# A change to a kernel

A Trainium2 kernel in Tile for eight cores. Each change is traced through the code before it is run; then its result is given, and at the end why.

## The inputs

From the reference program:

~~~python
kernel_name = 'mk_seq_preln_d1_jaxref_r4_21166e'
_drawn_inputs = setup_float32
def setup_float32(seed: int=0):
    np.random.seed(seed)
    _w = jnp.asarray
    def _L0_attn_setup():
        import jax, jax.numpy as jnp
        import numpy as np
        N_EMBED = 512
        N_HEAD = 16
        HEAD_DIM = N_EMBED // N_HEAD
        BATCH, SEQ = (2, 512)
        def _rotate_half(t):
            d = t.shape[-1] // 2
            x1, x2 = (t[..., :d], t[..., d:])
            return jnp.concatenate([-x2, x1], axis=-1)
        key = jax.random.key(0)
        k1, k2, k3 = jax.random.split(key, 3)
        x = jax.random.normal(k1, (BATCH, SEQ, N_EMBED), dtype=jnp.float32)
        w_attn = jax.random.normal(k2, (N_EMBED, (N_HEAD + 2) * HEAD_DIM), dtype=jnp.float32) * N_EMBED ** (-0.5)
        w_out = jax.random.normal(k3, (N_EMBED, N_EMBED), dtype=jnp.float32) * N_EMBED ** (-0.5)
        return {'x': x, 'w_attn': w_attn, 'w_out': w_out}
    _L0_attn_in = _L0_attn_setup()
    def _L0_ffn_setup():
        import jax, jax.numpy as jnp
        import numpy as np
        SEQ, BS, D, F, E = (256, 2, 512, 512, 8)
        key = jax.random.key(0)
        ks = jax.random.split(key, 8)
        s = 0.02
        return {'hidden_states': jax.random.normal(ks[0], (SEQ, BS, D), jnp.float32), 'router_w': jax.random.normal(ks[1], (D, E), jnp.float32) * s, 'gate_w': jax.random.normal(ks[2], (E, D, F), jnp.float32) * s, 'up_w': jax.random.normal(ks[3], (E, D, F), jnp.float32) * s, 'down_w': jax.random.normal(ks[4], (E, F, D), jnp.float32) * s, 'shared_gate_w': jax.random.normal(ks[5], (D, F), jnp.float32) * s, 'shared_up_w': jax.random.normal(ks[6], (D, F), jnp.float32) * s, 'shared_down_w': jax.random.normal(ks[7], (F, D), jnp.float32) * s}
    _L0_ffn_in = _L0_ffn_setup()
    _d = {'L0_attn_x': _L0_attn_in['x'], 'L0_attn_w_attn': _L0_attn_in['w_attn'], 'L0_attn_w_out': _L0_attn_in['w_out'], 'L0_ffn_router_w': _L0_ffn_in['router_w'], 'L0_ffn_gate_w': _L0_ffn_in['gate_w'], 'L0_ffn_up_w': _L0_ffn_in['up_w'], 'L0_ffn_down_w': _L0_ffn_in['down_w'], 'L0_ffn_shared_gate_w': _L0_ffn_in['shared_gate_w'], 'L0_ffn_shared_up_w': _L0_ffn_in['shared_up_w'], 'L0_ffn_shared_down_w': _L0_ffn_in['shared_down_w']}
    _x0 = _d['L0_attn_x']
    _d['L0_attn_x'] = jax.random.normal(jax.random.fold_in(jax.random.key(0), 1), (8, 512, 512), dtype=_x0.dtype)
    del _x0
    return _d
def setup_float32(seed=0):
    import zlib
    import numpy as np
    out = dict(_drawn_inputs(seed))
    spreads = {}
    factors = {'L0_ffn_router_w': 2.862,
     'L0_ffn_gate_w': 2.704,
     'L0_ffn_up_w': 2.676,
     'L0_ffn_down_w': 2.676}
    for name, (base, spread) in spreads.items():
        noise = np.random.default_rng([zlib.crc32(name.encode()), seed]).standard_normal(out[name].shape)
        drawn = base * np.exp(spread * noise) if base else spread * noise
        out[name] = jnp.asarray(drawn.astype(out[name].dtype))
    for name, factor in factors.items():
        out[name] = (out[name] * factor).astype(out[name].dtype)
    return out
def setup_inputs():
    return {k: jnp.asarray(v).astype(jnp.bfloat16) for k, v in setup_float32(0).items()}
~~~

## The kernel

This version passes the check below. Parts that the changes do not touch are left out, as marked.

~~~python
import contextlib
import ml_dtypes
import numpy as np
import concourse.bass as bass
import concourse.tile as tile
from concourse import mybir
from concourse.libnrt import PhysicalAddress, get_dma_mask_from_physical, logical_to_physical_core_id
BF = mybir.dt.bfloat16
F32 = mybir.dt.float32
I32 = mybir.dt.int32
I16 = mybir.dt.int16
ACT = mybir.ActivationFunctionType
ALU = mybir.AluOpType
AX = mybir.AxisListType
ENG = mybir.EngineType
# ... lines 16 to 24 stand in the diff
EPS = 1e-5
ROUNDS = (512 + CAP - 1) // CAP
BIG = 4096.0
def input_shard_spec():
    return {"L0_attn_x": (("core_a", "core_b", "hbm"), None, None)}
def _consts():
    bf = ml_dtypes.bfloat16
    pos = (10000.0 ** ((-2.0 * np.arange(0, HD, 2, dtype=np.float32) - 1.0) / HD)).astype(np.float32)
    ang = np.arange(512, dtype=np.float32)[:, None] * pos[None, :]
    cos, sin = np.cos(ang).T, np.sin(ang).T
    cosT = np.tile(cos, (8, 1))
    sinT = np.tile(np.concatenate([-sin, sin], 0), (4, 1))
    trig = np.concatenate([cosT, sinT], 1).astype(np.float32)
    ident = np.eye(128)
    tri = np.triu(np.ones((128, 128)), 1)
    ones = np.ones((128, 128))
    sel = np.zeros((128, 5, 32))
# ... lines 42 to 45 left out
    msk = np.zeros((128, 128))
    msk[:, [0, 1, 32, 33]] = 1.0
    base = np.tile(CAP * np.arange(8.0) / 128, (128, 1))
    mats = np.concatenate([ident, tri, ones, sel.reshape(128, 160), msk, base], axis=1).astype(bf)
    w8 = np.tile(np.tile(8.0 - np.arange(8), 4)[None, :], (128, 1))
    part = np.arange(128.0)[:, None] + 128 * np.arange(8.0)[None, :]
# ... lines 52 to 60 stand in the diff
    out = outs[0]
    trigc, matsc, f32c, slotc = _consts()
    trig_d = nc.inline_tensor(trigc, name="trigc")
# ... lines 64 to 70 stand in the diff
        fc32 = cp.tile([128, f32c.shape[1]], F32, name="fc32")
        sl16 = cp.tile([128, NSLOT], I16, name="sl16")
        wo = wp.tile([128, 4, 512], BF, name="wo")
        wr = wp.tile([128, 4, 8], BF, name="wr")
        wsg, wsu, wsd = (wp.tile([128, 4, 512], BF, name=n) for n in ("wsg", "wsu", "wsd"))
        weg, weu, wed = ([wp.tile([128, 4, 512], BF, name=f"{n}{e}") for e in range(m)] for n, m in (("weg", NE), ("weu", NE), ("wed", EARLY)))
        ident, tri, ones = (mt[:, 128 * i : 128 * (i + 1)] for i in range(3))
        sel = mt[:, 384:544].rearrange("p (c m) -> p c m", m=32)
        msk = mt[:, 544:672]
        base128 = mt[:, 672:680]
        ident32 = fc32[:, 0:128]
        w8 = fc32[:, 128:160].rearrange("p (t e) -> p t e", e=8)
        partid = fc32[:, 160:168]
# ... lines 84 to 97 stand in the diff
        slotrow = rrow[:].bitcast(I16)[:, 0:512]
        flag = kp.tile([1, 1], F32, name="flag")
        bad = kp.tile([1, 1], I32, name="bad")
# ... lines 101 to 106 stand in the diff
        xg = kp.tile([128, 4, NSLOT], BF, name="xg")
        def outproj(tb, pw):
            tsl = slice(tb * 128, tb * 128 + 128)
            for c in range(4):
                nc.tensor.matmul(pw, lhsT=attnT[:, c, tsl], rhs=wo[:, c, :], start=c == 0, stop=False)
            nc.tensor.matmul(pw, lhsT=ident, rhs=x_sb[:, tb, :], start=False, stop=True)
        def ln2_stats(pw, sp):
# ... lines 114 to 116 left out
            nc.vector.bn_stats(out=st[:], in_=pw)
            nc.vector.bn_aggr(out=mv[:], in_=st[:])
            nc.vector.tensor_scalar(out=rs[:], in0=mv[:, 1:2], scalar1=EPS, scalar2=None, op0=ALU.add)
            nc.gpsimd.tensor_tensor(out=rs[:], in0=rs[:], in1=mhalf4[:, 0:1], op=ALU.pow)
            return mv, rs
        def ln2_shift(mv, rs, sp):
            nm = sp.tile([128, 1], F32, name="nm")
            nc.gpsimd.tensor_scalar(out=nm[:], in0=mv[:, 0:1], scalar1=rs[:], scalar2=-1.0, op0=ALU.mult, op1=ALU.mult)
            return nm
        def ln2_norm(src, mv, rs, sp):
            n2f = sp.tile([128, 512], F32, name="t1")
            nc.vector.tensor_scalar(out=n2f[:], in0=src, scalar1=mv[:, 0:1], scalar2=rs[:], op0=ALU.subtract, op1=ALU.mult)
            return n2f
        def ln2(tb, pw, sp):
            mv, rs = ln2_stats(pw, sp)
            nc.vector.tensor_copy(out=x1[:, tb, :], in_=pw)
            n2f = ln2_norm(x1[:, tb, :], mv, rs, sp)
            nc.gpsimd.tensor_copy(out=n2[:, 0, tb, :], in_=n2f[:])
            nc.gpsimd.tensor_tensor(out=n2[:, 1, tb, :], in0=n2f[:], in1=n2[:, 0, tb, :], op=ALU.subtract)
        def transp(tb, hl, pt, act):
            for dc in range(4):
                nc.tensor.transpose(pt[:, dc, :], n2[:, hl, tb, dc * 128 : (dc + 1) * 128], ident)
            if act:
                nc.scalar.copy(out=n2T[:, hl, :, tb * 128 : tb * 128 + 128], in_=pt[:])
            else:
                nc.vector.tensor_copy(out=n2T[:, hl, :, tb * 128 : tb * 128 + 128], in_=pt[:])
        def shared_gu_mm(qh, fc, p, parts=(0, 1)):
            hsl = slice(qh * 256, qh * 256 + 256)
            for i in parts:
# ... lines 146 to 166 stand in the diff
        def route_a(pl, sp, ties):
            mxl = sp.tile([128, 4], F32, name="mxl", bufs=1)
            nc.vector.reduce_max(out=mxl[:], in_=pl[:], axis=AX.X)
            nc.scalar.activation(out=sc[:], in_=mxl[:], func=ACT.Tanh, scale=0.5)
            mxb = mxl[:].unsqueeze(2).broadcast_to([128, 4, 8])
            if ties:
                eq = sp.tile([128, 4, 8], F32, name="eq", bufs=1)
                nc.vector.tensor_tensor(out=eq[:], in0=pl[:], in1=mxb, op=ALU.is_equal)
                nc.vector.tensor_tensor(out=eq[:], in0=eq[:], in1=w8, op=ALU.mult)
                em = sp.tile([128, 4], F32, name="em", bufs=1)
                nc.vector.reduce_max(out=em[:], in_=eq[:], axis=AX.X)
                nc.vector.tensor_tensor(out=oh[:], in0=em[:].unsqueeze(2).broadcast_to([128, 4, 8]), in1=w8, op=ALU.is_equal)
# ... lines 179 to 184 stand in the diff
                    nc.tensor.matmul(ppos[:, tb, :], lhsT=ones, rhs=base128, start=True, stop=False)
                for t2 in range(tb):
                    nc.tensor.matmul(ppos[:, tb, :], lhsT=ones, rhs=oh[:, t2, :], start=t2 == 0 and not base, stop=False)
                nc.tensor.matmul(ppos[:, tb, :], lhsT=tri, rhs=oh[:, tb, :], start=tb == 0 and not base, stop=True)
        def slots_fast(ppos, sp):
            t1 = sp.tile([128, 4, 8], F32, name="rt1", bufs=1)
            nc.vector.tensor_tensor(out=t1[:], in0=ppos[:], in1=oh[:], op=ALU.mult)
# ... lines 192 to 205 stand in the diff
                nc.scalar.activation(out=xs[:, tb, :], in_=n2[:, 0, tb, :], func=ACT.Copy, scale=sc[:, tb : tb + 1])
        def build_g():
            for h in range(2):
# ... lines 209 to 246 stand in the diff
                nc.sync.dma_start(out=t[:], in_=ins[f"L0_ffn_shared_{k}_w"][:, :].rearrange("(c p) n -> p c n", p=128))
            nc.sync.dma_start(out=wr[:], in_=ins["L0_ffn_router_w"][:, :].rearrange("(c p) n -> p c n", p=128))
            nc.sync.dma_start(out=sl16[:], in_=slot_d[:, :])
            for e in range(NE):
                for t, k in ((weg, "gate"), (weu, "up")):
                    nc.sync.dma_start(out=t[e][:], in_=ins[f"L0_ffn_{k}_w"][e, :, :].rearrange("(c p) n -> p c n", p=128))
            for e in range(EARLY):
# ... lines 254 to 260 stand in the diff
                return pr.tile([128, 2, 512], F32, name="ps")
            wa = ap.tile([128, 4, 576], BF, name="wa")
            trig = ap.tile([128, 1024], F32, name="trig")
            xv = x[0, :, :].rearrange("(t p) d -> p t d", p=128)
# ... lines 265 to 270 left out
            nc.sync.dma_start(out=fc32[:], in_=f32_d[:, :])
            nc.sync.dma_start(out=trig[:], in_=trig_d[:, :])
            load_rest()
# ... lines 274 to 279 stand in the diff
                pw = ps_tile()
                nc.tensor.matmul(pw[:, 0, :], lhsT=wu[:, 0:128], rhs=wu[:], start=True, stop=True)
            xT = ap.tile([128, 4, 512], BF, name="xT")
            wk4 = ap.tile([128, 2, 4, 128], BF, name="wk4")
            c4 = ap.tile([128, 576], BF, name="c4")
            ck4 = ap.tile([128, 2, 128], BF, name="ck4")
            m4 = ap.tile([128, 512], BF, name="m4")
# ... lines 287 to 290 left out
            mm4 = ap.tile([128, 4, 128], BF, name="mm4")
            nc.vector.memset(mm4[:], 0.0)
            for tb in range(4):
                pt = pr.tile([128, 4, 128], BF, name="ps")
                for dc in range(4):
                    nc.tensor.transpose(pt[:, dc, :], x_sb[:, tb, dc * 128 : (dc + 1) * 128], ident)
                nc.scalar.copy(out=xT[:, :, tb * 128 : (tb + 1) * 128], in_=pt[:])
# ... lines 298 to 300 left out
            nc.vector.tensor_scalar(out=mm4[:, :, 0], in0=mv4[:, :, 0], scalar1=-1.0, scalar2=None, op0=ALU.mult)
            nc.vector.scalar_tensor_tensor(out=mm4[:, :, 1], in0=mv4[:, :, 0], scalar=-1.0, in1=mm4[:, :, 0], op0=ALU.mult, op1=ALU.subtract)
            nc.vector.tensor_copy(out=mm4[:, :, 32:34], in_=mm4[:, :, 0:2])
            nc.gpsimd.tensor_copy(out=wk4[:, 0, :, :].rearrange("p c (r d) -> p c r d", r=4), in_=wa[:, :, 512:544].unsqueeze(2).broadcast_to([128, 4, 4, 32]))
# ... lines 305 to 314 left out
            for j, sl in ((1, slice(512, 576)), (0, slice(0, 512))):
                pc = ps_tile()[:, 0, 0 : sl.stop - sl.start]
# ... lines 317 to 337 left out
                p = pp.tile([128, 512], F32, name="pm")
                proj(c, 0, p[:, 0:256], qh * 256, 256)
                return p[:, 0:256]
            def rope_el(c, qh, p):
                sl = slice(qh * 256, qh * 256 + 256)
                t1 = sp.tile([128, 512], F32, name="t1")
                t2 = sp.tile([128, 512], F32, name="t2")
# ... lines 345 to 358 left out
            t1 = sp.tile([128, 512], F32, name="t1")
            t2 = sp.tile([128, 512], F32, name="t2")
            H = (slice(0, 256), slice(256, 512))
            u1 = sp.tile([128, 512], F32, name="t1")
            u2 = sp.tile([128, 512], F32, name="t2")
# ... lines 364 to 387 left out
            def scores(u):
                qh, c, kp = u
# ... lines 390 to 438 left out
            def post_out(tb):
                pw = pp.tile([128, 512], F32, name="pm")
# ... lines 441 to 448 left out
                p = pp.tile([128, 512], F32, name="pm")[:].bitcast(BF).rearrange("p (a c n) -> p a c n", a=2, c=4)
# ... lines 450 to 453 left out
            def shared_gu(qh, fc):
                p = pp.tile([128, 2, 256], F32, name="pm")
                shared_gu_mm(qh, fc, p)
                shared_gu_act(qh, fc, p, sp)
            for i, c, qh in ((0, 1, 0), (1, 2, 0), (3, 3, 0), (4, 0, 1), (5, 1, 1), (7, 2, 1), (8, 3, 1)):
                at(i, lambda c=c, qh=qh: rope(c, qh))
# ... lines 460 to 465 left out
            at(13, lambda: check_max(pp.tile([128, 512], F32, name="pm")[:]))
# ... lines 467 to 469 left out
            units = [(qh, c, kp) for qh in range(2) for c in range(4) for kp in range(2)]
            for i, u in enumerate(units):
# ... lines 472 to 477 left out
                for f in fill.get(i, ()):
                    f()
                if 0 < i <= 8 and i % 2 == 0:
# ... lines 481 to 489 stand in the diff
            half = [b.bitcast(BF)[:, 0:512].rearrange("p (c n) -> p c n", c=4) for b in bank]
            small = [b[:, 0:32].rearrange("p (t e) -> p t e", e=8) for b in bank]
            shared_gu_mm(0, 0, pair[0])
            pv_tr(1, 3, (0,), True)
            pv_tr(1, 3, (1,))
            shared_gu_act(0, 0, pair[0], sp)
            outproj(2, bank[4])
            s2 = ln2_stats(bank[4], sp)
            d2 = ln2_shift(*s2, sp)
            outproj(3, bank[5])
            s3 = ln2_stats(bank[5], sp)
            d3 = ln2_shift(*s3, sp)
            shared_gu_mm(0, 1, pair[1])
            shared_gu_mm(0, 2, pair[2])
            pl = small[6]
            logits(pl, 0)
            logits(pl, 1)
            f2 = ln2_norm(bank[4], *s2, sp)
            nc.scalar.activation(out=n2[:, 0, 2, :], in_=bank[4], func=ACT.Identity, scale=s2[1][:], bias=d2[:])
            nc.gpsimd.tensor_tensor(out=n2[:, 1, 2, :], in0=f2[:], in1=n2[:, 0, 2, :], op=ALU.subtract)
            f3 = ln2_norm(bank[5], *s3, sp)
            nc.scalar.activation(out=n2[:, 0, 3, :], in_=bank[5], func=ACT.Identity, scale=s3[1][:], bias=d3[:])
            nc.vector.tensor_tensor(out=n2[:, 1, 3, :], in0=f3[:], in1=n2[:, 0, 3, :], op=ALU.subtract)
            transp(2, 0, half[0], True)
            shared_gu_mm(0, 3, pair[3], (0,))
            transp(3, 0, half[7], True)
# ... lines 516 to 528 stand in the diff
                shared_gu_act(0, fc, pair[fc], sp, ths[fc - 1])
            for tb in (2, 3):
# ... lines 531 to 592 stand in the diff
            def arm_root(arm):
                lo = arm.logical - arm.logical % 8
                return [PhysicalAddress.from_phys(logical_to_physical_core_id(lo + r, arm.node_id_4), node_id=arm.node_id_4) for r in range(8)]
            def finish(cc):
                for arm in tc.SwitchCoreId([ENG.Pool, ENG.SP], n=256):
                    me = arm.logical % 8
                    peers = arm_root(arm)
                    root = peers[0]
                    if me:
                        for k, (dh, tb) in enumerate(chunks):
                            dsl = slice(dh * 256, dh * 256 + 256)
                            cc.remote_dma(rv[:, me - 1, tb, dsl], ob[:, tb, dsl], remote_sem=cc.sems[k], pid=root.pnc, routing_id=root.rid, dma_engine_mask=get_dma_mask_from_physical(arm.pa.phys, root.phys))
                    else:
                        cc.wait_entry_barrier(synchronizes=[rv[:]])
                        inc = sum(get_dma_mask_from_physical(p.phys, root.phys).bit_count() for p in peers[1:])
                        for k, (dh, tb) in enumerate(chunks):
# ... lines 609 to 630 stand in the diff
                                for qb in range(4):
                                    qsl = slice(qb * 128, qb * 128 + 128)
                                    p1 = pp.tile([128, 512], F32, name="pm")
                                    nc.tensor.matmul(p1[:], lhsT=qk[r, c, qsl], rhs=qk[r, 4, :], start=True, stop=True, tile_position=(h * 32, 0))
                                    m = sp.tile([128, 1], F32, name="m")
# ... lines 636 to 652 stand in the diff
                                        nc.tensor.matmul(po[r, :], lhsT=vt[:, kb, 0:32], rhs=ptS[:, kb, :], start=kb == 0, stop=kb == 3, tile_position=(0, h * 32))
                                    nc.vector.tensor_copy(out=attnT[r, c, qsl], in_=po[r, :])
                        for tb in range(4):
                            pw = pp.tile([128, 512], F32, name="pm")
                            outproj(tb, pw[:])
                            ln2(tb, pw[:], sp)
                            for hl in range(2):
                                transp(tb, hl, pp.tile([128, 4, 128], BF, name="pm"), False)
                        for qh in range(2):
                            for fc in range(4):
# ... lines 663 to 672 stand in the diff
                        route_a(pl, sp, True)
                        ppos = pp.tile([128, 4, 8], F32, name="ptt")
# ... lines 675 to 701 stand in the diff
~~~

## The check

Each version is built for the chip and then run in the instruction-level simulator with its race detector on. The run must end, and the outputs must be finite and agree with the reference within bounds. A version can fail by a data race, a semaphore race, a deadlock, NaN or inf, wrong values, a read of memory that it has not written, or a refusal by the build. The simulator fills memory that was never written with NaN and refuses most reads of bytes that still belong to an earlier tile. Tile gives a tile its slot at its first write; tiles of one tag take their slots in the order in which the code first writes them, while other ready work may be reordered; a deadlock over slots is found when the kernel is built. The race detector takes semaphore waits and drains, with what follows from them, as order. Queue order serves between TensorE's matmuls and transposes, except in the row-tile case below; on another engine it does not order a compute instruction's write after an earlier compute instruction's read, whatever the distance. It also counts as data races, when nothing orders them, two engines on one PSUM bank and 32-partition quadrant, reads included; two matmuls from different row tiles of one tiling mode into one bank and quadrant; and two Pool instructions in which different Q7 cores both read or both write the same 16 partitions, the cores being counted from each operand's start partition. A wait on an engine's compute instruction covers its earlier compute instructions. Most reads of SBUF or PSUM bytes last written under another tensor's name are refused, padding included.

## Change 1, to the kernel above

~~~diff
--- before.py
+++ after.py
@@ -16,9 +16,8 @@
 PSUM = bass.MemoryType.PSUM
 HD = 32
 NE = 8
-CAP = 96
+CAP = 128
 NSLOT = NE * CAP
-NK = NSLOT // 128
 EARLY = 1
 SCALE = HD ** -0.5
 SAFE = 70.0
@@ -52,9 +51,24 @@
     ab = np.zeros((128, 2))
     ab[[0, 2], 0] = ab[[1, 3], 1] = 1.0
     base = np.tile(np.tile(CAP * np.arange(8.0), 4)[None, :], (128, 1))
-    f32 = np.concatenate([ident, w8, part, ab, np.full((128, 4), EPS), np.full((128, 4), -0.5), base], axis=1).astype(np.float32)
+    f32 = np.concatenate([ident, w8, part, ab, np.full((128, 4), EPS), np.full((128, 4), -0.5), base, np.ones((128, 8))], axis=1).astype(np.float32)
     slots = np.tile(np.arange(NSLOT)[None, :], (128, 1)).astype(np.int16)
     return trig, mats, f32, slots
+class Banks:
+    def __init__(self, banks, **names):
+        self.banks, self.names, self.turn = banks, names, {}
+    def tile(self, shape, dtype, name, bufs=None):
+        i = self.turn[name] = self.turn.get(name, -1) + 1
+        b = self.banks[self.names[name][i % len(self.names[name])]]
+        if dtype != F32:
+            b = b.bitcast(dtype)
+        n = int(np.prod(shape[1:]))
+        b = b[:, 0:n]
+        if len(shape) == 3:
+            b = b.rearrange("p (a n) -> p a n", a=shape[1])
+        if len(shape) == 4:
+            b = b.rearrange("p (a b n) -> p a b n", a=shape[1], b=shape[2])
+        return b
 def kernel(tc, ins, outs):
     nc = tc.nc
     x = ins["L0_attn_x"]
@@ -64,7 +78,7 @@
     mats_d = nc.inline_tensor(matsc, name="matsc")
     f32_d = nc.inline_tensor(f32c, name="f32c")
     slot_d = nc.inline_tensor(slotc, name="slotc")
-    with tc.tile_pool(name="const", bufs=1) as cp, tc.tile_pool(name="wts", bufs=1) as wp, tc.tile_pool(name="keep", bufs=1) as kp:
+    with tc.tile_pool(name="const", bufs=1) as cp, tc.tile_pool(name="wts", bufs=1) as wp, tc.tile_pool(name="keep", bufs=1) as kp, contextlib.ExitStack() as outer:
         hx = cp.tile([128, 8, 512], BF, name="hx")
         x_sb, hs = hx[:, 0:4, :], hx[:, 4:8, :]
         mt = cp.tile([128, matsc.shape[1]], BF, name="mt")
@@ -84,14 +98,15 @@
         mA, mB = fc32[:, 168:169], fc32[:, 169:170]
         eps4, mhalf4 = fc32[:, 170:174], fc32[:, 174:178]
         base = fc32[:, 178:210].rearrange("p (t e) -> p t e", e=8)
+        ones8 = fc32[:, 210:218]
         x1 = cp.tile([128, 4, 512], F32, name="x1")
         n2 = cp.tile([128, 2, 4, 512], BF, name="n2")
         n2T = cp.tile([128, 2, 4, 512], BF, name="n2T")
         ob, xs = n2[:, 0, :, :], n2[:, 1, :, :]
-        y = n2T[:].rearrange("p a b n -> p (a b) n")[:, 0:NK, :]
+        y = n2T[:, 0, :, :]
         qa = kp.tile([128, 9, 512], BF, name="qa")
         qk, attnT = qa[:, 0:5, :], qa[:, 5:9, :]
-        S = qa[:, 0:NK, :]
+        S, yT = qa[:, 0:4, :], qa[:].rearrange("p a n -> p (a n)")[:, 2048:4608].rearrange("p (a n) -> p a n", a=4)
         vt = kp.tile([128, 4, 33], BF, name="vt")
         rstd = kp.tile([128, 4], F32, name="rstd")
         rrow = kp.tile([128, 512], F32, name="rrow")
@@ -101,6 +116,10 @@
         sc = kp.tile([128, 4], F32, name="sc")
         slot = kp.tile([128, 4], F32, name="slot")
         rk = kp.tile([128, 4, 8], F32, name="rk")
+        first = kp.tile([128, 9], F32, name="first")
+        nums = kp.tile([1, 16], I32, name="nums")
+        dense = kp.tile([128, 2, 4], BF, name="dense")
+        ohw = kp.tile([128, 4, 8], BF, name="ohw")
         oh = kp.tile([128, 4, 8], BF, name="oh")
         G = kp.tile([128, 4, NSLOT], BF, name="G")
         he = G[:].rearrange("p a n -> p (a n)").rearrange("p (e f s) -> p e f s", e=NE, f=4)
@@ -146,21 +165,16 @@
                 w = (wsg, wsu)[i]
                 for dc in range(4):
                     nc.tensor.matmul(p[:, i, :], lhsT=w[:, dc, fc * 128 : (fc + 1) * 128], rhs=n2T[:, 0, dc, hsl], start=dc == 0, stop=dc == 3)
-        def shared_gu_tanh(p, sp):
-            th = sp.tile([128, 256], F32, name="th")
-            nc.scalar.activation(out=th[:], in_=p[:, 0, :], func=ACT.Tanh, scale=0.5)
-            return th
-        def shared_gu_act(qh, fc, p, sp, th=None):
-            hsl = slice(qh * 256, qh * 256 + 256)
-            th = th or shared_gu_tanh(p, sp)
-            ga = sp.tile([128, 256], F32, name="ga")
-            nc.vector.scalar_tensor_tensor(out=ga[:], in0=th[:], scalar=1.0, in1=p[:, 0, :], op0=ALU.add, op1=ALU.mult)
-            nc.vector.scalar_tensor_tensor(out=hs[:, fc, hsl], in0=ga[:], scalar=0.5, in1=p[:, 1, :], op0=ALU.mult, op1=ALU.mult)
-        def shared_down(tb, dsl, pd, start=True):
+        def shared_gu_silu(p, sp):
+            g = sp.tile([128, 256], F32, name="g")
+            nc.scalar.activation(out=g[:], in_=p[:, 0, :], func=ACT.Silu)
+            return g
+        def shared_gu_act(qh, fc, p, sp, g=None):
+            g = g or shared_gu_silu(p, sp)
+            nc.vector.tensor_tensor(out=hs[:, fc, qh * 256 : qh * 256 + 256], in0=g[:], in1=p[:, 1, :], op=ALU.mult)
+        def shared_down(tb, dsl, pd):
             for fc in range(4):
-                nc.tensor.matmul(pd, lhsT=hs[:, fc, tb * 128 : tb * 128 + 128], rhs=wsd[:, fc, dsl], start=start and fc == 0, stop=fc == 3)
-        def shared_add(tb, dsl, pd):
-            nc.vector.tensor_tensor(out=x1[:, tb, dsl], in0=pd, in1=x1[:, tb, dsl], op=ALU.add)
+                nc.tensor.matmul(pd, lhsT=hs[:, fc, tb * 128 : tb * 128 + 128], rhs=wsd[:, fc, dsl], start=fc == 0, stop=False)
         def logits(pl, tb):
             for i in range(8):
                 nc.tensor.matmul(pl[:, tb, :], lhsT=n2T[:, i // 4, i % 4, tb * 128 : (tb + 1) * 128], rhs=wr[:, i % 4, :], start=i == 0, stop=i == 7)
@@ -179,6 +193,9 @@
             else:
                 nc.vector.tensor_tensor(out=oh[:], in0=pl[:], in1=mxb, op=ALU.is_equal)
             nc.vector.tensor_scalar(out=sc[:], in0=sc[:], scalar1=0.5, scalar2=0.5, op0=ALU.mult, op1=ALU.add)
+        def counts(pc, oh):
+            for tb in range(4):
+                nc.tensor.matmul(pc, lhsT=ones, rhs=oh[:, tb, :], start=tb == 0, stop=tb == 3)
         def ranks(ppos, base):
             for tb in range(4):
                 if base:
@@ -192,14 +209,30 @@
             nc.vector.reduce_sum(out=slot[:], in_=t1[:], axis=AX.X)
         def slots_of(r, sp):
             t1 = sp.tile([128, 4, 8], F32, name="rt1", bufs=1)
-            t2 = sp.tile([128, 4, 8], F32, name="rt2", bufs=1)
-            nc.vector.tensor_scalar(out=t1[:], in0=r[:], scalar1=float(CAP), scalar2=BIG, op0=ALU.is_ge, op1=ALU.mult)
-            nc.vector.tensor_scalar(out=t2[:], in0=r[:], scalar1=0.0, scalar2=BIG, op0=ALU.is_lt, op1=ALU.mult)
-            nc.vector.tensor_tensor(out=t1[:], in0=t1[:], in1=t2[:], op=ALU.add)
-            nc.vector.tensor_tensor(out=t1[:], in0=t1[:], in1=base, op=ALU.add)
-            nc.vector.tensor_tensor(out=t1[:], in0=t1[:], in1=r[:], op=ALU.add)
-            nc.vector.tensor_tensor(out=t1[:], in0=t1[:], in1=oh[:], op=ALU.mult)
+            t2 = sp.tile([128, 4], F32, name="rt2", bufs=1)
+            nc.vector.tensor_scalar(out=t1[:], in0=r[:], scalar1=0.0, scalar2=None, op0=ALU.is_ge)
+            nc.vector.tensor_tensor(out=ohw[:], in0=t1[:], in1=oh[:], op=ALU.mult)
+            nc.vector.tensor_scalar(out=t1[:], in0=r[:], scalar1=float(CAP), scalar2=None, op0=ALU.is_lt)
+            nc.vector.tensor_tensor(out=ohw[:], in0=t1[:], in1=ohw[:], op=ALU.mult)
+            nc.vector.tensor_tensor(out=t1[:], in0=base, in1=r[:], op=ALU.add)
+            nc.vector.tensor_tensor(out=t1[:], in0=t1[:], in1=ohw[:], op=ALU.mult)
             nc.vector.reduce_sum(out=slot[:], in_=t1[:], axis=AX.X)
+            nc.vector.reduce_sum(out=t2[:], in_=ohw[:], axis=AX.X)
+            nc.vector.tensor_scalar(out=t2[:], in0=t2[:], scalar1=-BIG, scalar2=BIG, op0=ALU.mult, op1=ALU.add)
+            nc.vector.tensor_tensor(out=slot[:], in0=slot[:], in1=t2[:], op=ALU.add)
+        def firsts(pc):
+            nc.vector.tensor_tensor_scan(out=first[:, 1:9], data0=ones8, data1=pc, initial=0.0, op0=ALU.mult, op1=ALU.add)
+            nc.vector.tensor_scalar(out=nums[:, 8:16], in0=first[0:1, 0:8], scalar1=512.0, scalar2=None, op0=ALU.min)
+        def dense_slots(oh, sp):
+            t1 = sp.tile([128, 4, 8], F32, name="rt3", bufs=1)
+            t2 = sp.tile([128, 8], F32, name="rt4", bufs=1)
+            t3 = sp.tile([128, 4], F32, name="rt5", bufs=1)
+            nc.vector.tensor_tensor(out=t2[:], in0=first[:, 0:8], in1=base[:, 0, :], op=ALU.subtract)
+            nc.vector.tensor_tensor(out=t1[:], in0=t2[:].unsqueeze(1).broadcast_to([128, 4, 8]), in1=oh[:], op=ALU.mult)
+            nc.vector.reduce_sum(out=t3[:], in_=t1[:], axis=AX.X)
+            nc.vector.tensor_tensor(out=t3[:], in0=t3[:], in1=slot[:], op=ALU.add)
+            nc.vector.tensor_copy(out=dense[:, 0, :], in_=t3[:])
+            nc.vector.tensor_tensor(out=dense[:, 1, :], in0=t3[:], in1=dense[:, 0, :], op=ALU.subtract)
         def make_xs():
             nc.gpsimd.tensor_scalar(out=xs[:, 3, :], in0=n2[:, 0, 3, :], scalar1=sc[:, 3:4], scalar2=None, op0=ALU.mult)
             for tb in range(3):
@@ -209,38 +242,32 @@
                 hsl = slice(h * NSLOT // 2, (h + 1) * NSLOT // 2)
                 for tb in range(4):
                     nc.vector.tensor_scalar(out=G[:, tb, hsl], in0=sl16[:, hsl], scalar1=slot[:, tb : tb + 1], scalar2=None, op0=ALU.is_equal)
-        def gather(bank, halves=(0, 1)):
+        def shaped(ap, e, dyn):
+            return ap.shape_from_register(nc.tensor.shape_register(e)) if dyn else ap
+        def gather(bank, halves=(0, 1), dyn=False):
             for half in halves:
-                hsl = slice(half * NSLOT // 2, (half + 1) * NSLOT // 2)
                 for dc in range(4):
-                    pg = bank(half * 4 + dc)[:, 0 : NSLOT // 2]
-                    for tb in range(4):
-                        nc.tensor.matmul(pg, lhsT=xs[:, tb, dc * 128 : (dc + 1) * 128], rhs=G[:, tb, hsl], start=tb == 0, stop=tb == 3)
-                    nc.scalar.copy(out=xg[:, dc, hsl], in_=pg)
+                    pg = bank(half * 4 + dc)
+                    for e in range(half * 4, half * 4 + 4):
+                        for tb in range(4):
+                            nc.tensor.matmul(shaped(pg[:, e % 4 * CAP : e % 4 * CAP + CAP], e, dyn), lhsT=xs[:, tb, dc * 128 : (dc + 1) * 128], rhs=shaped(G[:, tb, e * CAP : e * CAP + CAP], e, dyn), start=tb == 0, stop=tb == 3)
+                    (nc.scalar.copy if dc % 2 == 0 else nc.vector.tensor_copy)(out=xg[:, dc, half * 512 : half * 512 + 512], in_=pg)
         def slot_rows(prow):
             for tb in range(4):
-                nc.tensor.matmul(prow[:, tb, :], lhsT=slot[:, tb : tb + 1].broadcast_to([128, 128]), rhs=ident32, start=True, stop=True)
+                for i in range(2):
+                    nc.tensor.matmul(prow[:, tb, :], lhsT=dense[:, i, tb : tb + 1].broadcast_to([128, 128]), rhs=ident, start=i == 0, stop=i == 1)
             nc.scalar.copy(out=slotrow, in_=prow.rearrange("p a b -> p (a b)"))
         def build_s():
-            for k in range(NK):
+            for k in range(4):
                 nc.vector.tensor_scalar(out=S[:, k, :], in0=slotrow, scalar1=partid[:, k : k + 1], scalar2=None, op0=ALU.is_equal)
-        def overflow(ppos, sp):
-            t1 = sp.tile([128, 4, 8], F32, name="rt2", bufs=1)
-            obf = sp.tile([128, 4, 8], BF, name="obf", bufs=1)
-            nc.vector.tensor_tensor(out=t1[:], in0=ppos[:], in1=base, op=ALU.subtract)
-            nc.vector.scalar_tensor_tensor(out=obf[:], in0=t1[:], scalar=float(CAP), in1=oh[:], op0=ALU.is_ge, op1=ALU.mult)
-            return obf
-        def trouble_mm(obf, po1):
-            for i in range(4):
-                nc.tensor.matmul(po1[:, 0:8], lhsT=ones[:, 0:1], rhs=obf[:, i, :], start=i == 0, stop=i == 3)
-            for i in range(4):
-                nc.tensor.matmul(po1[:, 8:16], lhsT=ones[:, 0:1], rhs=oh[:, i, :], start=i == 0, stop=i == 3)
-        def trouble(sp, po1):
-            om = sp.tile([1, 2], F32, name="om", bufs=1)
-            nc.vector.reduce_sum(out=om[:], in_=po1.rearrange("p (a e) -> p a e", a=2), axis=AX.X)
-            nc.vector.scalar_tensor_tensor(out=om[:, 0:1], in0=om[:, 1:2], scalar=-512.0, in1=om[:, 0:1], op0=ALU.add, op1=ALU.add)
-            nc.vector.tensor_tensor(out=om[:, 0:1], in0=om[:, 0:1], in1=flag[:], op=ALU.add)
-            nc.vector.tensor_scalar(out=bad[:], in0=om[:, 0:1], scalar1=0.5, scalar2=None, op0=ALU.is_gt)
+        def trouble(pc, sp):
+            om = sp.tile([1, 1], F32, name="om", bufs=1)
+            nc.vector.reduce_max(out=om[:], in_=pc[0:1, :], axis=AX.X)
+            nc.vector.scalar_tensor_tensor(out=om[:], in0=om[:], scalar=float(CAP), in1=flag[:], op0=ALU.is_gt, op1=ALU.add)
+            nc.vector.scalar_tensor_tensor(out=om[:], in0=first[0:1, 8:9], scalar=512.0, in1=om[:], op0=ALU.is_gt, op1=ALU.add)
+            nc.vector.tensor_scalar(out=bad[:], in0=om[:], scalar1=0.5, scalar2=None, op0=ALU.is_gt)
+        def load_nums(o, engine):
+            return nc.values_load_multi_w_load_instructions(nums[0:1, o : o + 8], engines=[engine], min_val=0, max_val=512, skip_runtime_bounds_check_because="clamped when written")[1]
         def load_rest():
             nc.sync.dma_start(out=wo[:], in_=ins["L0_attn_w_out"][:, :].rearrange("(c p) n -> p c n", p=128))
             for t, k in ((wsg, "gate"), (wsu, "up"), (wsd, "down")):
@@ -254,7 +281,7 @@
                 nc.sync.dma_start(out=wed[e][:], in_=ins["L0_ffn_down_w"][e, :, :].rearrange("(c p) n -> p c n", p=128))
         with tc.tile_pool(name="att", bufs=1) as ap, tc.tile_pool(name="fr", bufs=2) as sp, contextlib.ExitStack() as stack:
             stack.enter_context(tc.manual_schedule())
-            pp = stack.enter_context(tc.tile_pool(name="attp", bufs=1, space=PSUM))
+            pp = outer.enter_context(tc.tile_pool(name="attp", bufs=1, space=PSUM))
             ring = stack.enter_context(contextlib.ExitStack())
             pr = ring.enter_context(tc.tile_pool(name="ringp", bufs=3, space=PSUM))
             def ps_tile():
@@ -274,6 +301,7 @@
             wu = ap.tile([128, 512], BF, name="wu")
             nc.vector.memset(wu[:], 0.0)
             nc.gpsimd.memset(vt[:, :, 32:33], 1.0)
+            nc.gpsimd.memset(first[:, 0:1], 0.0)
             wue = ap.tile([128, 1], BF, name="wue")
             nc.scalar.activation(out=wue[:], in_=wu[:, 0:1], func=ACT.Exp)
             for _ in range(7):
@@ -481,9 +509,11 @@
                     pv(*units[i - 1][0:2])
                 if 1 < i <= 8 and i % 2:
                     pv_tr(*units[i - 2][0:2], (0, 1))
+            wus = ap.tile([128, 1], BF, name="wus")
+            nc.scalar.activation(out=wus[:], in_=wue[:], func=ACT.Silu)
             pv(1, 3)
             ring.close()
-            pq = stack.enter_context(tc.tile_pool(name="postp", bufs=1, space=PSUM))
+            pq = outer.enter_context(tc.tile_pool(name="postp", bufs=1, space=PSUM))
             bank = [pq.tile([128, 512], F32, name=f"b{i}")[:] for i in range(6)]
             bank += [pp.tile([128, 512], F32, name=n)[:] for n in ("pm", "pzo")]
             pair = [b.rearrange("p (a n) -> p a n", a=2) for b in bank]
@@ -516,13 +546,15 @@
             shared_gu_mm(0, 3, pair[3], (1,))
             transp(2, 1, half[0], True)
             transp(3, 1, half[7], False)
-            ths = [shared_gu_tanh(pair[fc], sp) for fc in (1, 2)]
+            ths = [shared_gu_silu(pair[fc], sp) for fc in (1, 2)]
             logits(pl, 2)
             logits(pl, 3)
             route_a(pl, sp, False)
             make_xs()
-            ppos = small[6]
+            ppos, pc = small[6], bank[6][:, 64:72]
+            counts(pc, oh)
             ranks(ppos, True)
+            nc.vector.tensor_scalar(out=nums[:, 0:8], in0=pc[0:1, :], scalar1=1.0, scalar2=float(CAP), op0=ALU.max, op1=ALU.min)
             slots_fast(ppos, sp)
             build_g()
             for fc in (1, 2):
@@ -531,62 +563,67 @@
                 nc.scalar.copy(out=x1[:, tb, :], in_=bank[2 + tb])
             shared_gu_mm(1, 0, pair[0])
             shared_gu_mm(1, 1, pair[7])
-            obf = overflow(ppos, sp)
-            gather(lambda k: bank[4 + k % 2], (0,))
+            num = load_nums(0, ENG.PE)
+            for e in (0, 4):
+                nc.tensor.move_shape([nc.tensor.shape_register(e + i) for i in range(4)], [[(1, num[e + i])] for i in range(4)])
+            gather(lambda k: bank[4 + k % 2], (0,), True)
+            firsts(pc)
             shared_gu_act(0, 3, pair[3], sp)
             shared_gu_act(1, 0, pair[0], sp)
             shared_gu_act(1, 1, pair[7], sp)
-            gather(lambda k: bank[4 + k % 2], (1,))
-            trouble_mm(obf, bank[6][0:1, 64:80])
+            gather(lambda k: bank[4 + k % 2], (1,), True)
+            dense_slots(oh, sp)
             check_flag(bank[6][:, 128:256])
-            trouble(sp, bank[6][0:1, 64:80])
+            trouble(pc, sp)
             shared_gu_mm(1, 2, pair[1])
             shared_gu_mm(1, 3, pair[2])
             for fc in (2, 3):
                 shared_gu_act(1, fc, pair[fc - 1], sp)
             slot_rows(bank[7].rearrange("p (a b) -> p a b", a=4))
-            for tb in range(4):
-                b = (0, 3, 4, 5)[tb]
-                shared_down(tb, slice(0, 256), bank[b][:, 0:256])
-                shared_add(tb, slice(0, 256), bank[b][:, 0:256])
         with tc.tile_pool(name="moe", bufs=1) as mp:
             rv = mp.tile([128, 7, 4, 512], BF, name="rv")
             for e in range(EARLY, NE):
                 wed.append(mp.tile([128, 4, 512], BF, name=f"wed{e}"))
                 nc.sync.dma_start(out=wed[e][:], in_=ins["L0_ffn_down_w"][e, :, :].rearrange("(c p) n -> p c n", p=128))
-            def gate_up(sp, pp):
+            def gate_up(sp, pp, dyn):
                 for e in range(NE):
-                    esl = slice(e * CAP, (e + 1) * CAP)
                     pgu = []
                     for w, n in ((weg, "pg"), (weu, "pu")):
                         p = pp.tile([128, 4, CAP], F32, name=n, bufs=2)
                         for fc in range(4):
                             for dc in range(4):
-                                nc.tensor.matmul(p[:, fc, :], lhsT=w[e][:, dc, fc * 128 : (fc + 1) * 128], rhs=xg[:, dc, esl], start=dc == 0, stop=dc == 3)
+                                nc.tensor.matmul(shaped(p[:, fc, :], e, dyn), lhsT=w[e][:, dc, fc * 128 : (fc + 1) * 128], rhs=shaped(xg[:, dc, e * CAP : e * CAP + CAP], e, dyn), start=dc == 0, stop=dc == 3)
                         pgu.append(p)
-                    th = sp.tile([128, 4, CAP], F32, name="th")
-                    nc.scalar.activation(out=th[:], in_=pgu[0][:], func=ACT.Tanh, scale=0.5)
-                    ga = sp.tile([128, 4, CAP], F32, name="ga")
-                    nc.vector.scalar_tensor_tensor(out=ga[:], in0=th[:], scalar=1.0, in1=pgu[0][:], op0=ALU.add, op1=ALU.mult)
-                    nc.vector.scalar_tensor_tensor(out=he[:, e, :, :], in0=ga[:], scalar=0.5, in1=pgu[1][:], op0=ALU.mult, op1=ALU.mult)
-            def down(dh, pp):
-                dsl = slice(dh * 256, dh * 256 + 256)
-                for k2 in range(NK // 2):
-                    py = pp.tile([128, 2, 256], F32, name="py", bufs=2)
+                    g = sp.tile([128, 4, CAP], BF, name="g")
+                    nc.scalar.activation(out=g[:], in_=pgu[0][:], func=ACT.Silu)
+                    nc.vector.tensor_tensor(out=he[:, e, :, :], in0=g[:], in1=pgu[1][:], op=ALU.mult)
+            def down(dh, pp, start, dyn):
+                for e in range(NE):
+                    py = pp.tile([128, 2, CAP], F32, name="py", bufs=2)
                     for i in range(2):
+                        d = (2 * dh + i) * 128
                         for fc in range(4):
-                            for j in range(4):
-                                e, o = divmod((2 * k2 + i) * 128 + 32 * j, CAP)
-                                nc.tensor.matmul(py[32 * j : 32 * j + 32, i, :], lhsT=he[:, e, fc, o : o + 32], rhs=wed[e][:, fc, dsl], start=fc == 0, stop=fc == 3, tile_position=(0, 32 * j), skip_group_check=True)
-                    nc.scalar.copy(out=y[:, 2 * k2 : 2 * k2 + 2, dsl], in_=py[:])
-            def combine(dh, tb, dst, pp, shared):
+                            nc.tensor.matmul(shaped(py[:, i, :], e, dyn), lhsT=wed[e][:, fc, d : d + 128], rhs=shaped(he[:, e, fc, :], e, dyn), start=fc == 0, stop=fc == 3)
+                    nc.scalar.copy(out=yT[:, 2 * dh : 2 * dh + 2, bass.ds(start[e], CAP)], in_=py[:])
+            def turn(dh, pp):
+                for h in range(2):
+                    pt = pp.tile([128, 2, 2, 128], BF, name=("pg", "pu")[h], bufs=2)
+                    for k in range(2):
+                        for i in range(2):
+                            nc.tensor.transpose(pt[:, k, i, :], yT[:, 2 * dh + i, (2 * h + k) * 128 : (2 * h + k + 1) * 128], ident)
+                    (nc.scalar.copy if h else nc.vector.tensor_copy)(out=y[:, 2 * h : 2 * h + 2, dh * 256 : dh * 256 + 256], in_=pt[:].rearrange("p k i n -> p k (i n)"))
+            def combine_a(dh, tb, pp):
+                pa = pp.tile([128, 256], F32, name="pa", bufs=2)
+                shared_down(tb, slice(dh * 256, dh * 256 + 256), pa[:])
+                return pa
+            def combine_b(dh, tb, dst, pp, pa=None):
                 dsl = slice(dh * 256, dh * 256 + 256)
                 tsl = slice(tb * 128, (tb + 1) * 128)
-                pa = pp.tile([128, 256], F32, name="pa", bufs=2)
-                for k in range(NK):
-                    nc.tensor.matmul(pa[:], lhsT=S[:, k, tsl], rhs=y[:, k, dsl], start=k == 0, stop=not shared and k == NK - 1)
-                if shared:
-                    shared_down(tb, dsl, pa[:], False)
+                new = pa is None
+                if new:
+                    pa = pp.tile([128, 256], F32, name="pa", bufs=2)
+                for k in range(4):
+                    nc.tensor.matmul(pa[:], lhsT=S[:, k, tsl], rhs=y[:, k, dsl], start=new and k == 0, stop=k == 3)
                 nc.vector.tensor_tensor(out=dst[:, tb, dsl], in0=pa[:], in1=x1[:, tb, dsl], op=ALU.add)
             groups = [list(range(8))]
             chunks = [(dh, tb) for dh in range(2) for tb in range(4)]
@@ -609,22 +646,27 @@
                             dsl = slice(dh * 256, dh * 256 + 256)
                             cc.wait_inc(cc.sems[k], inc, acquire=[rv[:, :, tb, dsl]])
                             nc.sync.dma_start(out=out[1:8, tb * 128 : (tb + 1) * 128, dsl].rearrange("r p d -> p r d"), in_=rv[:, :, tb, dsl])
-            def experts(rows):
-                with tc.tile_pool(name="exs", bufs=2) as sp, tc.tile_pool(name="exp", bufs=1, space=PSUM) as pp:
-                    gate_up(sp, pp)
-                    if rows:
+            pp = Banks(bank, pg=(0, 1), pu=(2, 3), py=(4, 5), pa=(6, 7), pm=(0, 1), ptt=(2, 3), po=(4, 5), pc=(4,))
+            def experts(dyn):
+                with tc.tile_pool(name="exs", bufs=2) as sp:
+                    start = load_nums(8, ENG.Activation)
+                    gate_up(sp, pp, dyn)
+                    if not dyn:
                         slot_rows(pp.tile([128, 4, 128], F32, name="pa", bufs=2)[:])
                     build_s()
                     for dh in range(2):
-                        down(dh, pp)
+                        down(dh, pp, start, dyn)
+                        pas = [combine_a(dh, tb, pp) for tb in range(2)]
+                        turn(dh, pp)
                         for tb in range(4):
-                            combine(dh, tb, ob, pp, dh == 1)
+                            pa = pas[tb] if tb < 2 else combine_a(dh, tb, pp)
+                            combine_b(dh, tb, ob, pp, pa)
                             dsl = slice(dh * 256, dh * 256 + 256)
                             nc.scalar.dma_start(out=out[0, tb * 128 : (tb + 1) * 128, dsl], in_=ob[:, tb, dsl])
             bv = nc.values_load(bad[0:1, 0:1], min_val=0, max_val=1)
             with tc.collective(replica_groups=groups, shared_outs=[rv[:]], sems=len(chunks)) as cc:
                 with tc.If(bv > 0, preferred_fallthrough_block=False) as cmp:
-                    with tc.tile_pool(name="slows", bufs=1) as sp, tc.tile_pool(name="slowp", bufs=2, space=PSUM) as pp:
+                    with tc.tile_pool(name="slows", bufs=1) as sp:
                         for c in range(4):
                             for h in range(4):
                                 r = slice(h * 32, h * 32 + 32)
@@ -636,17 +678,17 @@
                                     nc.vector.reduce_max(out=m[:], in_=p1[:], axis=AX.X)
                                     nm = sp.tile([128, 1], F32, name="nm")
                                     nc.vector.tensor_scalar(out=nm[:], in0=m[:], scalar1=-SCALE, scalar2=None, op0=ALU.mult)
-                                    pe = sp.tile([128, 512], F32, name="t1")
+                                    pe = G[:, 0, :].bitcast(F32)
                                     z = sp.tile([128, 1], F32, name="z")
                                     nc.scalar.activation(out=pe[:], in_=p1[:], func=ACT.Exp, scale=SCALE, bias=nm[:], accum_out=z[:])
                                     rzz = sp.tile([128, 1], F32, name="rzz")
                                     nc.vector.reciprocal(out=rzz[:], in_=z[:])
-                                    pb = sp.tile([128, 512], BF, name="pb")
+                                    pb = G[:, 1, 0:512]
                                     nc.vector.tensor_scalar(out=pb[:], in0=pe[:], scalar1=rzz[:], scalar2=None, op0=ALU.mult)
                                     pt = pp.tile([128, 4, 128], BF, name="ptt")
                                     for kb in range(4):
                                         nc.tensor.transpose(pt[:, kb, :], pb[:, kb * 128 : (kb + 1) * 128], ident)
-                                    ptS = sp.tile([128, 4, 128], BF, name="ptS")
+                                    ptS = G[:, 1, 512:1024].rearrange("p (a n) -> p a n", a=4)
                                     nc.vector.tensor_copy(out=ptS[:], in_=pt[:])
                                     po = pp.tile([128, 128], F32, name="po")
                                     for kb in range(4):
@@ -663,10 +705,6 @@
                                 p = pp.tile([128, 2, 256], F32, name="pm")
                                 shared_gu_mm(qh, fc, p)
                                 shared_gu_act(qh, fc, p, sp)
-                        for tb in range(4):
-                            pw = pp.tile([128, 512], F32, name="pm")
-                            shared_down(tb, slice(0, 256), pw[:, 0:256])
-                            shared_add(tb, slice(0, 256), pw[:, 0:256])
                         pl = pp.tile([128, 4, 8], F32, name="ptt")
                         for tb in range(4):
                             logits(pl, tb)
@@ -675,27 +713,32 @@
                         ranks(ppos, False)
                         nc.vector.tensor_copy(out=rk[:], in_=ppos[:])
                         make_xs()
+                    def route_round(sp, pp):
+                        slots_of(rk, sp)
+                        build_g()
+                        pc = pp.tile([128, 8], F32, name="pc")
+                        counts(pc[:], ohw)
+                        firsts(pc[:])
+                        dense_slots(ohw, sp)
+                        gather(lambda k: pp.tile([128, 512], F32, name="pa", bufs=2)[:])
                     with tc.For_i(0, ROUNDS - 1, 1):
                         nc.vector.tensor_scalar(out=rk[:], in0=rk[:], scalar1=-float(CAP), scalar2=None, op0=ALU.add)
-                        with tc.tile_pool(name="ovs", bufs=1) as sp, tc.tile_pool(name="ovp", bufs=1, space=PSUM) as pp:
-                            slots_of(rk, sp)
-                            build_g()
-                            prow = pp.tile([128, 4, 128], F32, name="pa", bufs=2)
-                            slot_rows(prow[:])
+                        with tc.tile_pool(name="ovs", bufs=1) as sp:
+                            route_round(sp, pp)
+                            slot_rows(pp.tile([128, 4, 128], F32, name="pa")[:])
                             build_s()
-                            gather(lambda k: pp.tile([128, 512], F32, name="pg", bufs=2))
-                            gate_up(sp, pp)
+                            start = load_nums(8, ENG.Activation)
+                            gate_up(sp, pp, False)
                             for dh in range(2):
-                                down(dh, pp)
+                                down(dh, pp, start, False)
+                                turn(dh, pp)
                                 for tb in range(4):
-                                    combine(dh, tb, x1, pp, False)
-                    with tc.tile_pool(name="rss", bufs=1) as sp, tc.tile_pool(name="rsp", bufs=1, space=PSUM) as pp:
+                                    combine_b(dh, tb, x1, pp)
+                    with tc.tile_pool(name="rss", bufs=1) as sp:
                         nc.vector.tensor_scalar(out=rk[:], in0=rk[:], scalar1=float(CAP * (ROUNDS - 1)), scalar2=None, op0=ALU.add)
-                        slots_of(rk, sp)
-                        build_g()
-                        gather(lambda k: pp.tile([128, 512], F32, name="pg", bufs=2))
+                        route_round(sp, pp)
+                    experts(False)
+                    finish(cc)
+                with cmp.Else():
                     experts(True)
                     finish(cc)
-                with cmp.Else():
-                    experts(False)
-                    finish(cc)
~~~

### Trace

1. The hunks in order.
- Constants: CAP 96→128, NSLOT 1024, NK gone; `fc32` gains eight columns of ones.
- New `Banks` helper hands out views of eight PSUM banks.
- `outer` stack; `y` is n2T[:,0]; `S` is qa flat 0:2048 and `yT` flat 2048:4608.
- New tiles `first`, `nums`, `dense`, `ohw`.
- Tanh gating becomes Silu; `shared_down` always opens a group.
- `counts`, `firsts`, `dense_slots` are new; `slots_of` is rewritten.
- `gather`, `gate_up` and `down` use register shapes on TensorE.
- `trouble` is rewritten; `load_nums` is new.
- attp and postp move to `outer`; the post-attention schedule changes.
- `down` makes a transposed output, `turn` transposes it, and combine splits in a and b.
- The slow path takes scratch from G and PSUM from `Banks`.

2. Constants. The columns before `ones8` are 128+32+8+2+4+4+32 = 210, so `fc32[:, 210:218]` holds the ones. `base128` is CAP·e/128 = e, exact in bf16, and summing over 128 partitions gives 128e. ROUNDS is 4. These agree.

3. SBUF space.
- const: 8192+1376+896+2048+3·8192 = 37088.
- wts: 4096+64+12288+65536+4096 = 86080.
- keep: qa 9216, G and xg 8192 each, rrow 2048, small tiles about 864: 28512.
- moe: rv 28672 and seven wed 28672: 57344.

The sum is 209024 of about 212,800, leaving about 3,800. `exs` needs 2·1024. `slows` needs t1 2048, g 1024 and about 450 of small tiles, about 3520. Both fit, `slows` by some 300 bytes; it fits only because pb and ptS now live in G.

4. PSUM space. attp holds pm and pzo, two banks. The ring's three two-bank tiles close before postp takes six. That makes eight, and no later pool asks for PSUM: every later `pp` is `Banks`, whose views stay inside one 512-word bank. A bf16 view of 512 elements takes 256 words. Closed.

5. Bank 6: can counting hurt logits? `counts(pc, oh)` starts a group at columns 64:72 and clears the bank's bits, but `pl` is finished and its last reader produces `oh`, on which counts depends. `ranks` then clears bits again, which leaves pc's data; the Trainium skill's PSUM page says that only bits are cleared. DVE reads pc after ranks in the code, and all these are one tile, `b`-style, so same-bank pairs of engines are serialised.

6. Register shapes. `nums[:, 0:8]` is counts clamped to 1..128, written by DVE before `load_nums(0, ENG.PE)`. `move_shape` fills registers 0..3 and 4..7. First expert: register 0, columns 0:n of `pg`; last: register 7, columns 384:384+n. Each expert's four tb matmuls close before the next `start`, so a bank-wide clear loses nothing. The implementation of the shape calls is not printed.

7. Does a full copy after a partial matmul read unwritten words? `(nc.scalar.copy ...)(out=xg..., in_=pg)` reads 512 words of banks 4 and 5. `outproj(2, bank[4])` and `outproj(3, bank[5])` wrote all 512 under the same tile names. For gate_up, banks 0 to 3 hold full pairs: shared_gu (1,0) in 0, (1,2) in 1, (1,3) in 2, (0,3) in 3. py reads 256 words of banks 4 and 5, again covered. The stale values are finite activations, so Silu gives finite numbers.

8. Banks 4 and 5 before gather: `nc.scalar.copy(out=x1[:, tb, :], in_=bank[2 + tb])` reads 4 and 5 earlier in the code, as do the LN reads. Tile places the write after them.

9. Dense positions. The scan computes state = 1·state + pc, so first[1:9] is the running count and first[0] is the gpsimd zero. For a token with expert e and rank r, slot = 128e+r; adding first[e]−128e gives first[e]+r, in 0..511. bf16 rounds that by at most 1, and `dense[:, 1]` keeps the remainder exactly. `slot_rows` adds both over an identity, so slotrow is exact and S compares it with 128k+p for k in 0..3.

10. yT. Expert e writes 128 columns from first[e]; columns past its count are garbage. Expert e+1 begins at first[e+1] and overwrites them. For the last expert, first[7]+count = 512, and its excess lies in 512..639, inside 640 columns and outside the 512 that `turn` reads. A zero-count expert writes garbage that the next one covers, or at 512 if none follows. The order matters: all these copies are on ScalarE, a strict FIFO by the Trainium skill's PSUM page, and they hit one tile that Tile tracks. How tracking treats `bass.ds(start[e], CAP)` is not printed; a conservative range only adds waits.

11. Orientation. py[:, i, :] has output features d = (2dh+i)·128 on partitions. `turn` transposes block (2h+k) into token rows, and `y[:, 2h:2h+2, dh*256...]` receives (i n) in feature order. combine multiplies S by y over k = 0..3. Correct. Every transpose run is 128 bf16, even and aligned.

12. Open groups. `combine_a(0)` and `(1)` open groups in banks 6 and 7; `turn` uses 0 to 3; `combine_b` continues with start False. combine_a(2) takes bank 6 after the read of tb 0. Nothing clears 6 or 7 between. Each dh takes four turns, so the parity repeats; the slow path's extra `slot_rows` swaps the two banks only.

13. Removed `shared_add`: formerly the first 256 columns went into x1. Now both halves go through combine_a, in both arms, and overflow rounds pass no pa, so the shared part is added once.

14. Aliases. S and yT overwrite qk and attnT after their last use (fast: outproj; slow: attention and outproj). he overwrites G after gather, 8·512 = 4096 elements, all of G. y overwrites n2T after logits and shared_gu. Columns of yT unwritten in slow rounds hold old finite qa data against zero S.

15. Operand rules. The Silu product and the scan each take one PSUM input. `trouble` reads pc once. No gpsimd instruction takes PSUM. Two `ths` tiles fit bufs=2 of g, and both are consumed before shared_gu_act(0,3) needs a slot, so no slot cycle. The bf16 `g` adds one rounding, like he itself.

16. Weighing: no printed line yields a fault. The riskiest access is the full read of a partly written bank, closed by the earlier full outproj and shared_gu writes; next is the overlapping yT write, closed by expert order on ScalarE. What remains is the unseen behaviour of register shapes. The version should pass.

Verdict before the run: it passes the check (chance of passing: 73 in 100).

### Result

The version passed the check.

## Why change 1 passed

A near version read memory that it had not written, or went out of bounds:

~~~text
concourse.bass_interp.WorkerFailure: Worker process crashed during simulation: 1 (exit code 1), 2 (exit code 1), 3 (exit code 1), 4 (exit code 1), 5 (exit code 1), 6 (exit code 1), 7 (exit code 1), 8 (exit code 1)
Worker 1 raised RuntimeError: Attempt to read data for psum tensor pg_7189 (id: 401) accessed memory that's potentially conflicting with
- pzo_1062 (line 503, id: 78)
(The other workers' errors are in this exception's `raised`, and on stderr.)
~~~

From that version to this one (the hunks that bear on the fault; one other is left out):

~~~diff
--- before.py
+++ after.py
@@ -55,4 +55,19 @@
     slots = np.tile(np.arange(NSLOT)[None, :], (128, 1)).astype(np.int16)
     return trig, mats, f32, slots
+class Banks:
+    def __init__(self, banks, **names):
+        self.banks, self.names, self.turn = banks, names, {}
+    def tile(self, shape, dtype, name, bufs=None):
+        i = self.turn[name] = self.turn.get(name, -1) + 1
+        b = self.banks[self.names[name][i % len(self.names[name])]]
+        if dtype != F32:
+            b = b.bitcast(dtype)
+        n = int(np.prod(shape[1:]))
+        b = b[:, 0:n]
+        if len(shape) == 3:
+            b = b.rearrange("p (a n) -> p a n", a=shape[1])
+        if len(shape) == 4:
+            b = b.rearrange("p (a b n) -> p a b n", a=shape[1], b=shape[2])
+        return b
 def kernel(tc, ins, outs):
     nc = tc.nc
@@ -64,5 +79,5 @@
     f32_d = nc.inline_tensor(f32c, name="f32c")
     slot_d = nc.inline_tensor(slotc, name="slotc")
-    with tc.tile_pool(name="const", bufs=1) as cp, tc.tile_pool(name="wts", bufs=1) as wp, tc.tile_pool(name="keep", bufs=1) as kp:
+    with tc.tile_pool(name="const", bufs=1) as cp, tc.tile_pool(name="wts", bufs=1) as wp, tc.tile_pool(name="keep", bufs=1) as kp, contextlib.ExitStack() as outer:
         hx = cp.tile([128, 8, 512], BF, name="hx")
         x_sb, hs = hx[:, 0:4, :], hx[:, 4:8, :]
@@ -267,5 +282,5 @@
         with tc.tile_pool(name="att", bufs=1) as ap, tc.tile_pool(name="fr", bufs=2) as sp, contextlib.ExitStack() as stack:
             stack.enter_context(tc.manual_schedule())
-            pp = stack.enter_context(tc.tile_pool(name="attp", bufs=1, space=PSUM))
+            pp = outer.enter_context(tc.tile_pool(name="attp", bufs=1, space=PSUM))
             ring = stack.enter_context(contextlib.ExitStack())
             pr = ring.enter_context(tc.tile_pool(name="ringp", bufs=3, space=PSUM))
@@ -499,5 +514,5 @@
             pv(1, 3)
             ring.close()
-            pq = stack.enter_context(tc.tile_pool(name="postp", bufs=1, space=PSUM))
+            pq = outer.enter_context(tc.tile_pool(name="postp", bufs=1, space=PSUM))
             bank = [pq.tile([128, 512], F32, name=f"b{i}")[:] for i in range(6)]
             bank += [pp.tile([128, 512], F32, name=n)[:] for n in ("pm", "pzo")]
@@ -632,6 +647,7 @@
                             cc.wait_inc(cc.sems[k], inc, acquire=[rv[:, :, tb, dsl]])
                             nc.sync.dma_start(out=out[1:8, tb * 128 : (tb + 1) * 128, dsl].rearrange("r p d -> p r d"), in_=rv[:, :, tb, dsl])
+            pp = Banks(bank, pg=(0, 1), pu=(2, 3), py=(4, 5), pa=(6, 7), pm=(0, 1), ptt=(2, 3), po=(4, 5), pc=(4,))
             def experts(dyn):
-                with tc.tile_pool(name="exs", bufs=2) as sp, tc.tile_pool(name="exp", bufs=1, space=PSUM) as pp:
+                with tc.tile_pool(name="exs", bufs=2) as sp:
                     start = load_nums(8, ENG.Activation)
                     gate_up(sp, pp, dyn)
@@ -651,5 +667,5 @@
             with tc.collective(replica_groups=groups, shared_outs=[rv[:]], sems=len(chunks)) as cc:
                 with tc.If(bv > 0, preferred_fallthrough_block=False) as cmp:
-                    with tc.tile_pool(name="slows", bufs=1) as sp, tc.tile_pool(name="slowp", bufs=2, space=PSUM) as pp:
+                    with tc.tile_pool(name="slows", bufs=1) as sp:
                         for c in range(4):
                             for h in range(4):
~~~

The easiest place to break is the read after a shortened matmul. `gate_up` writes `shaped(p[:, fc, :], e, dyn)`, only as many columns as the expert has tokens (at least one, by the clamp in `nums`), and the Silu then reads all of `pgu[0][:]`. With a fresh PSUM tile the columns past the count still belong to whichever tile held the bank before. The near version took `pg` from `tc.tile_pool(name="exp", bufs=1, space=PSUM)`, and its message names exactly that: a read of `pg_7189` meets bytes of `pzo_1062`. The message does not name the reading instruction; the code leaves the Silu in `gate_up` of the dynamic arm, because `turn`, the other user of `pg` there, writes everything that it reads.

The check's rule decides it: most reads of bytes last written under another tensor's name are refused, and the message shows that this one was. Here `pp = Banks(bank, pg=(0, 1), ...)` returns views of the tiles `b0` to `b5`, `pm` and `pzo`, kept alive by `outer.enter_context`. The old bytes therefore carry the same name and were fully written: by `shared_gu_mm(1, 0, pair[0])`, `(1, 2)` in pair[1], `(1, 3)` in pair[2], `(0, 3)` in pair[3], and by `outproj` in banks 4 and 5. The extra columns hold finite leftovers. In `yT` the next expert's copy overwrites them, or they lie past column 511, which `turn` does not read.

On a chip. No chip run of this version is shown, and a pass in the simulator leaves that open.

The trace in hindsight. The forecast was right. Step 7 decided it: it asked what the full read meets after a partial matmul and named the earlier full writes under the same tile names; step 10 closed where the garbage goes. Step 4 saw that later tiles are `Banks` views but not that this is what keeps the name.

Step 9's "bf16 rounds that by at most 1" holds: for integers from 256 to 511 bf16 steps by 2, so the error is at most 1. Step 3's sum recounts to 209024, leaving about 3,800.

Steps 6 and 10 leaned on unprinted behaviour of register shapes and `bass.ds`; the pass settles both for the simulator only.

To carry over. When a matmul's output is shortened by a runtime shape but its consumer still reads the full tile, check which tile name last wrote the remaining columns and whether those leftovers are finite and later discarded.
